# A change to a kernel

A Trainium2 kernel in raw Bass. Each change is traced through the code before it is run; then its result is given, and at the end why.

## The inputs

The reference program's inputs, by name, type and shape:

~~~text
L0_attn_hidden_states: float32 [8, 512, 128]
L0_attn_q_w: float32 [128, 128]
L0_attn_k_w: float32 [128, 128]
L0_attn_v_w: float32 [128, 128]
L0_attn_b_w: float32 [4, 128]
L0_attn_q_cw: float32 [128, 4]
L0_attn_k_cw: float32 [128, 4]
L0_attn_v_cw: float32 [128, 4]
L0_attn_fir_short_w: float32 [4, 32, 5]
L0_attn_fir_long_w: float32 [4, 32, 64]
L0_attn_mlp1_w: float32 [128, 144]
L0_attn_mlp1_b: float32 [128]
L0_attn_mlp2_w: float32 [4, 128]
L0_attn_mlp2_b: float32 [4]
L0_attn_logit_temp: float32 [1]
L0_attn_conv_res_logit: float32 [4]
L0_attn_norm_w: float32 [32]
L0_attn_o_w: float32 [128, 128]
L0_ffn_gate_w: float32 [8, 128]
L0_ffn_lb_bias: float32 [8]
L0_ffn_w1: float32 [8, 128, 128]
L0_ffn_w2: float32 [8, 128, 128]
L0_ffn_cfc: float32 [128, 128]
L0_ffn_cproj: float32 [128, 128]
L0_c: float32 [8, 128]
L0_wmod: float32 [128, 768]
L1_attn_Wq: float32 [128, 128]
L1_attn_bq: float32 [128]
L1_attn_Wk: float32 [128, 128]
L1_attn_bk: float32 [128]
L1_attn_Wv: float32 [128, 128]
L1_attn_bv: float32 [128]
L1_attn_Wo: float32 [128, 128]
L1_attn_bo: float32 [128]
L1_attn_Wt: float32 [128, 1]
L1_attn_bt: float32 [1]
L1_attn_Wg: float32 [128, 128]
L1_attn_bg: float32 [128]
L1_ffn_Wqkv: float32 [6, 128, 3072]
L1_ffn_q_scale: float32 [6, 64]
L1_ffn_k_scale: float32 [6, 64]
L1_ffn_Wo: float32 [6, 1024, 128]
L1_ffn_ln_g: float32 [6, 128]
L1_ffn_ln_b: float32 [6, 128]
L1_ffn_W1: float32 [6, 128, 682]
L1_ffn_b1: float32 [6, 682]
L1_ffn_W2: float32 [6, 341, 128]
L1_ffn_b2: float32 [6, 128]
L1_c: float32 [8, 128]
L1_wmod: float32 [128, 768]
~~~

## The kernel

This version passes the check below. Parts that the changes do not touch are left out, as marked.

~~~python
from contextlib import ExitStack
import concourse.bass as bass
from concourse import mybir
from concourse.alu_op_type import AluOpType as ALU
F32 = mybir.dt.float32
ACT = mybir.ActivationFunctionType
AX = mybir.AxisListType.X
ds = bass.ds
P = 128
NB = 8
T = 512
LN_EPS = 1e-5
H0, D0 = 4, 32
CH = 32
NCH = T // CH
FIR_S, FIR_L = 5, 64
PROB_FLOOR = 0.02
def semaphores(nc, ctx, names):
    return {n: ctx.enter_context(nc.semaphore(n)) for n in names.split()}
def end_of_body(nc, s):
    for h in s.values():
        nc.gpsimd.sem_clear(h)
    nc.all_engine_barrier()
def stage(nc, names, count, body):
    with ExitStack() as ctx:
        s = semaphores(nc, ctx, names)
        def once(i):
            with nc.Block() as block:
                body(block, i, s)
            end_of_body(nc, s)
        if count == 1:
            once(0)
        else:
            with nc.Fori(0, count) as i:
                once(i)
LN_SEMS = "ln_mean ln_xc ln_sq ln_var ln_log ln_rstd ln_norm ln_out "
def ln_tensor(pe, s, x, mean_w, sq, ps_mean, ps_var):
    pe.matmul(ps_mean, mean_w, x, start=True, stop=True).then_inc(s["ln_mean"], 1)
    pe.wait_ge(s["ln_sq"], 1)
    pe.matmul(ps_var, mean_w, sq, start=True, stop=True).then_inc(s["ln_var"], 1)
def ln_scalar(act, s, xc, sq, ps_var, rstd, eps):
    act.wait_ge(s["ln_xc"], 1)
    act.activation(sq, xc, ACT.Square).then_inc(s["ln_sq"], 1)
    act.wait_ge(s["ln_var"], 1)
    act.activation(rstd, ps_var, ACT.Ln, bias=eps).then_inc(s["ln_log"], 1)
    act.wait_ge(s["ln_log"], 1)
    act.activation(rstd, rstd, ACT.Exp, scale=-0.5).then_inc(s["ln_rstd"], 1)
def ln_vector(dve, s, x, xc, ps_mean, rstd, gain, shift, out):
    dve.wait_ge(s["ln_mean"], 1)
    dve.tensor_tensor(xc, x, ps_mean, ALU.subtract).then_inc(s["ln_xc"], 1)
    dve.wait_ge(s["ln_rstd"], 1)
    dve.wait_ge(s["ln_xc"], 1)
    dve.tensor_tensor(xc, xc, rstd, ALU.mult).then_inc(s["ln_norm"], 1)
    dve.wait_ge(s["ln_norm"], 1)
    dve.tensor_scalar(out, xc, gain, shift, ALU.mult, ALU.add).then_inc(s["ln_out"], 1)
def nested(nc, names, i, body):
    with ExitStack() as ctx:
        s = semaphores(nc, ctx, names)
        with nc.Block() as block:
            body(block, i, s)
        end_of_body(nc, s)
class Chain:
    def __init__(self, eng, sem):
        self.eng, self.sem, self.n = eng, sem, 0
    def __call__(self, ins):
        self.n += 1
        ins.then_inc(self.sem, 1)
        self.eng.wait_ge(self.sem, self.n)
def modulation_stage(nc, dram, consts, PS, MOD):
    with ExitStack() as ctx:
        def sb(n, shape):
            return ctx.enter_context(nc.sbuf_tensor("mod_" + n, shape, F32))
# ... lines 73 to 77 left out
            def _(sp):
                for l in range(2):
                    sp.dma_start(cT[l][:, :], dram[f"cT{l}"]).then_inc(s["c_in"], 16)
                    sp.dma_start(wm[l][:, :], dram[f"wmod{l}"]).then_inc(s["c_in"], 16)
                for tile, src in consts:
                    sp.dma_start(tile, src).then_inc(s["const_in"], 16)
                sp.wait_ge(s["const_in"], 16 * len(consts))
            @block.scalar
            def _(act):
                act.wait_ge(s["c_in"], 64)
                for l in range(2):
                    act.activation(cT[l][:, :], cT[l][:, :], ACT.Silu).then_inc(s["c_silu"], 1)
            @block.tensor
            def _(pe):
                pe.wait_ge(s["c_silu"], 2)
                for l in range(2):
                    for j in range(6):
                        mm = pe.matmul(PS[:, l, j * NB:(j + 1) * NB], wm[l][:, j * P:(j + 1) * P],
                                       cT[l][:, :], start=True, stop=True)
                    mm.then_inc(s["mod_ps"], 1)
# ... lines 98 to 113 left out
def delta_attention_stage(nc, dram, g, PS):
    X, MOD, eps, mean_w, ident = g.X, g.MOD0, g.eps, g.mean_w, g.ident
    with ExitStack() as ctx:
        def sb(n, shape):
            return ctx.enter_context(nc.sbuf_tensor("delta_" + n, shape, F32))
# ... lines 119 to 139 left out
        V = vpad[:, FIR_L - 1:]
# ... lines 141 to 143 left out
        U, WT, UA, S = sb("U", [P, T]), sb("WT", [P, T]), sb("UA", [P, CH]), sb("S", [P, D0])
        SH, LO, DE = sb("SH", [P, T]), sb("LO", [P, T]), sb("DE", [P, T])
# ... lines 146 to 151 left out
        def c3(a):
            return a.rearrange("p (n c) -> p n c", c=CH)
        def mask(j):
            return masks[:, j:j + 1, :].broadcast_to([P, NCH, CH])
        def setup(block, i, s):
            @block.sync
            def _(sp):
                for tile, src in loads:
                    sp.dma_start(tile, src).then_inc(s["w_in"], 16)
            @block.gpsimd
            def _(pool):
                pool.memset(vpad[:, 0:FIR_L - 1], 0.0).then_inc(s["pool_done"], 1)
                for j in range(3):
                    pool.memset(pad[j][:, 0:3], 0.0).then_inc(s["pool_done"], 1)
                pool.wait_ge(s["pool_done"], 4)
            @block.scalar
            def _(act):
                act.wait_ge(s["w_in"], 16 * len(loads))
                step = Chain(act, s["act_step"])
                step(act.activation(cres[:, :], cres[:, :], ACT.Sigmoid))
                step(act.activation(tscr[:, 0:1], ltemp[:, :], ACT.Abs))
                step(act.activation(tscr[:, 0:1], tscr[:, 0:1], ACT.Exp, scale=-1.0))
                step(act.activation(tscr[:, 0:1], tscr[:, 0:1], ACT.Ln, bias=1.0))
            @block.vector
            def _(dve):
                dve.wait_ge(s["act_step"], 4)
                step = Chain(dve, s["dve_step"])
                step(dve.scalar_tensor_tensor(tscr[:, 1:2], ltemp[:, :], 0.0, tscr[:, 0:1], ALU.max, ALU.add))
                step(dve.reciprocal(itemp[:, :], tscr[:, 1:2]))
        stage(nc, "w_in pool_done act_step dve_step", 1, setup)
        def body(block, b, s):
            xb = X[:, ds(b, 1), :].rearrange("p a t -> p (a t)")
            @block.tensor
            def _(pe):
# ... lines 186 to 192 left out
                def blocks(bank, a, c, done):
                    for n in range(NCH):
                        for h in range(H0):
                            r, f = slice(32 * h, 32 * h + 32), slice(CH * n, CH * n + CH)
                            mm = pe.matmul(PS[r, bank, f], a[r, f], c[r, f], start=True, stop=True,
                                           tile_position=(32 * h, 32 * h))
                    mm.then_inc(done, 1)
# ... lines 200 to 202 left out
                for lev in range(4):
# ... lines 204 to 206 left out
                    if lev < 3:
                        blocks(5, Zi, Y, s["mm_XY"])
                    else:
                        blocks(5, Y, Zi, s["mm_XY"])
                pe.wait_ge(s["inv_out"], 1)
# ... lines 212 to 317 left out
            def _(dve):
# ... lines 319 to 349 left out
                for lev in range(4):
# ... lines 351 to 355 left out
                    if lev < 3:
                        step(dve.tensor_tensor(Xi[:, :], Xi[:, :], PS[:, 5, :], ALU.subtract))
                    else:
                        dve.tensor_tensor(Zi[:, :], Zi[:, :], PS[:, 5, :], ALU.subtract).then_inc(s["inv_out"], 1)
                dve.memset(S[:, :], 0.0).then_inc(s["state"], 1)
                taps = [(SH, firs, FIR_S, k) for k in range(FIR_S)] + [(LO, firl, FIR_L, k) for k in range(FIR_L)]
                def tap():
                    if taps:
                        dst, f, K, k = taps.pop(0)
                        src = vpad[:, FIR_L - K + k:FIR_L - K + k + T]
                        if k == 0:
                            step(dve.tensor_scalar(dst[:, :], src, f[:, 0:1], None, ALU.mult))
                        else:
                            step(dve.scalar_tensor_tensor(dst[:, :], src, f[:, k:k + 1], dst[:, :],
                                                          ALU.mult, ALU.add))
# ... lines 371 to 397 left out
                def g4(a):
                    return a.rearrange("p (g k) -> p g k", k=4)
                def bc(a):
                    return a.rearrange("p (g k) -> p g k", k=1).broadcast_to([P, 16, 4])
# ... lines 402 to 431 left out
def experts_stage(nc, dram, g, PS):
    X, MOD, eps, mean_w, ident = g.X, g.MOD0, g.eps, g.mean_w, g.ident
    NE = 8
    with ExitStack() as ctx:
        def sb(n, shape):
            return ctx.enter_context(nc.sbuf_tensor("moe_" + n, shape, F32))
# ... lines 438 to 448 left out
        def setup(block, i, s):
            @block.sync
            def _(sp):
                for tile, src in loads:
                    sp.dma_start(tile, src).then_inc(s["w_in"], 16)
                sp.wait_ge(s["w_in"], 16 * len(loads))
        stage(nc, "w_in", 1, setup)
        def body(block, b, s):
            xb = X[:, ds(b, 1), :].rearrange("p a t -> p (a t)")
            @block.tensor
            def _(pe):
# ... lines 460 to 465 left out
                def up(e):
                    if e >= 2:
                        pe.wait_ge(s["act_relu"], e - 1)
                    pe.matmul(PS[:, 4 + e % 2, :], w1[:, e, :], hn[:, :], start=True, stop=True).then_inc(s["mm_up"], 1)
                def spread(e):
                    if e >= 2:
                        pe.wait_ge(s["hid_ready"], e - 1)
                    pe.matmul(PS[:, 6 + e % 2, :], esel[:, e, :], weT[:, :], start=True, stop=True).then_inc(s["mm_we"], 1)
                def down(e):
                    if e < NE:
                        pe.wait_ge(s["hid_ready"], e + 1)
                    else:
                        pe.wait_ge(s["act_sq"], e + 1)
                    rhs = hid[:, e % 2, :] if e < NE else act2[:, e % 2, :]
                    pe.matmul(PS[:, 1, :], w2[:, e, :], rhs, start=(e == 0), stop=(e == NE)).then_inc(s["mm_down"], 1)
                up(0)
# ... lines 482 to 545 left out
TOPK = T // 4
TAKEN = -1e30
GH = 2
NT = 4 * GH
NG = H1 // GH
COUNTS = 5
ACT_COUNTS = 2
AIM = TOPK - 4.3
Z0, SLOPE, REACH = 0.697, 0.313 * T, 0.8
def topk_attention_stage(nc, dram, g, PS):
    X, MOD, eps, mean_w, ident = g.X, g.MOD1, g.eps, g.mean_w, g.ident
    with ExitStack() as ctx:
        def sb(n, shape, dt=F32):
            return ctx.enter_context(nc.sbuf_tensor("topk_" + n, shape, dt))
# ... lines 560 to 569 left out
        NC_ = H1 * 4
# ... lines 571 to 573 left out
        S, E, W = sb("S", [P, 3 * NT, T]), sb("E", [P, 3 * NT, T]), sb("W", [P, 2 * NT, T])
# ... lines 575 to 579 left out
        PT = sb("PT", [P, 2, T])
        mod = sb("mod", [P, 6])
        def setup(block, i, s):
            @block.sync
            def _(sp):
                for tile, src in loads:
                    sp.dma_start(tile, src).then_inc(s["w_in"], 16)
                sp.wait_ge(s["w_in"], 16 * len(loads))
            @block.gpsimd
            def _(pool):
                pool.memset(Vt[:, :, :, D1:], 1.0).then_inc(s["ones"], 1)
                pool.wait_ge(s["ones"], 1)
                pool.memset(ones[:, :], 1.0).then_inc(s["ones"], 1)
                pool.wait_ge(s["ones"], 2)
        stage(nc, "w_in ones", 1, setup)
        def project(block, b, s):
# ... lines 596 to 651 left out
            def _(dve):
# ... lines 653 to 664 left out
                for j in range(2):
                    dve.wait_ge(s["norm_ready"], j + 1)
                    step(dve.tensor_scalar(qks[:, j, :], qks[:, j, :], 1e-12, None, ALU.max))
                    step(dve.reciprocal(qks[:, j, :], qks[:, j, :]))
                    sc = itemp[:, 1:2] if j == 0 else 1.0
                    dve.scalar_tensor_tensor(qk[:, j, :], qk[:, j, :], sc, qks[:, j, :], ALU.mult, ALU.mult)\
                       .then_inc(s["qk_norm"], 1)
# ... lines 672 to 680 left out
                def by_head(bank_cols):
                    return bank_cols.rearrange("p (t h) -> p h t", t=4)
# ... lines 683 to 692 left out
        def search(block, b, s):
            def S_(n):
                return S[:, n % (3 * NT), :]
            def E_(n):
                return E[:, n % (3 * NT), :]
            def W_(n):
                return W[:, n % (2 * NT), :]
            @block.tensor
            def _(pe):
                def score(n):
                    h, t = n // 4, n % 4
                    pe.wait_ge(s["q_ready"], h + 1)
                    if n >= 4:
                        pe.wait_ge(s["exp_ready"], n - 3)
                    pe.matmul(PS[:, n % 4, :], qm[:, h % 2, t * P:(t + 1) * P], qk[:, 1, :], start=True, stop=True)\
                      .then_inc(s["mm_score"], 1)
                def turn(n):
                    pe.wait_ge(s["p_ready"], n + 1)
                    if n >= 2:
                        pe.wait_ge(s["pT_ready"], n - 1)
                    for k in range(4):
                        mm = pe.transpose(PS[:, 4 + n % 2, k * P:(k + 1) * P], E_(n)[:, k * P:(k + 1) * P], ident[:, :])
                    mm.then_inc(s["mm_pT"], 1)
                def values(n):
                    gr, i = n // NT, n % NT
                    pe.wait_ge(s["pT_ready"], n + 1)
                    if i == 0 and gr >= 2:
                        pe.wait_ge(s["out_ready"], gr - 1)
                    for k in range(4):
                        mm = pe.matmul(PS[:, 6 + gr % 2, i * (D1 + 1):(i + 1) * (D1 + 1)],
                                       PT[:, n % 2, k * P:(k + 1) * P], Vt[:, k, n // 4, :],
                                       start=(k == 0), stop=(k == 3))
                    mm.then_inc(s["mm_pv"], 1)
# ... lines 726 to 744 left out
                def load(n):
                    act.wait_ge(s["mm_score"], n + 1)
                    if n >= 3 * NT:
                        act.wait_ge(s["w_ready"], n // NT - 2)
                        act.wait_ge(s["mm_pT"], n - 3 * NT + 1)
                    act.activation(S_(n), PS[:, n % 4, :], ACT.Copy).then_inc(s["s_ready"], 1)
                    act.activation(E_(n), PS[:, n % 4, :], ACT.Exp).then_inc(s["exp_ready"], 1)
                def count(n, k):
                    if n % NT == 0 and k:
                        act.wait_ge(s["t_ready%d" % k], n // NT)
                    act.wait_ge(s["s_ready"], n + 1)
                    if n - NT >= 2:
                        act.wait_ge(s["act_count%d" % k], n - NT - 1)
                    act.activation(junk[:, 2 * k + n % 2, :], S_(n), ACT.Sign, bias=tc[:, 0, n:n + 1], scale=-1.0,
                                   accum_out=signs[:, n:n + 1]).then_inc(s["act_count%d" % k], 1)
                def rest(n):
                    act.wait_ge(s["w_ready"], n // NT + 1)
                    act.activation(W_(n), W_(n), ACT.Exp).then_inc(s["u_ready"], 1)
                def turned(n):
                    act.wait_ge(s["mm_pT"], n + 1)
                    if n >= 2:
                        act.wait_ge(s["mm_pv"], n - 1)
                    act.activation(PT[:, n % 2, :], PS[:, 4 + n % 2, :], ACT.Copy).then_inc(s["pT_ready"], 1)
# ... lines 768 to 785 left out
                def mask_q(h):
                    if h >= 2:
                        pool.wait_ge(s["mm_score"], 4 * (h - 1))
                    pool.tensor_scalar(qm[:, h % 2, :], qk[:, 0, :], hm[:, h:h + 1], 1.0, ALU.mult, ALU.mult)\
                        .then_inc(s["q_ready"], 1)
# ... lines 791 to 800 left out
            def _(dve):
                step = Chain(dve, s["dve_step"])
                def gs(gr):
                    return slice(gr * NT, (gr + 1) * NT)
                def counted(gr, rnd):
                    return NT * (rnd if gr == 0 else COUNTS + (COUNTS - ACT_COUNTS) * (gr - 1) + rnd)
                def update(gr, k):
                    c = gs(gr)
                    if gr and k <= ACT_COUNTS:
                        dve.wait_ge(s["act_count%d" % (k - 1)], NT * gr)
                        step(dve.tensor_scalar(tc[:, 1, c], signs[:, c], -0.5, T / 2.0, ALU.mult, ALU.add))
                    else:
                        dve.wait_ge(s["dve_count"], counted(gr, k - (ACT_COUNTS if gr else 0)))
                    step(dve.tensor_scalar(up[:, c], tc[:, 1, c], AIM, None, ALU.is_ge))
                    step(dve.tensor_scalar(dn[:, c], tc[:, 1, c], AIM, None, ALU.is_lt))
                    def both(m):
                        return m[:, c].rearrange("p (a c) -> p a c", a=1).broadcast_to([P, 2, NT])
# ... lines 818 to 824 left out
                    if gr and k < ACT_COUNTS:
                        ins.then_inc(s["t_ready%d" % k], 1)
                    else:
                        step(ins)
                def count(gr, rnd):
                    before = counted(gr, rnd)
                    for n in range(gr * NT, (gr + 1) * NT):
                        dve.wait_ge(s["s_ready"], n + 1)
                        if before + n % NT >= 2:
                            dve.wait_ge(s["dve_count"], before + n % NT - 1)
                        yield n, dve.tensor_scalar(above[:, n % 2, :], S_(n), tc[:, 0, n:n + 1], 0.0, ALU.is_gt, ALU.add,
                                                   accum_out=tc[:, 1, n:n + 1]).then_inc(s["dve_count"], 1)
                def take(gr):
                    c = gs(gr)
                    if gr >= 2:
                        dve.wait_ge(s["p_ready"], NT * (gr - 1))
                    last = COUNTS - 1 - (ACT_COUNTS if gr else 0)
                    for n, _ in count(gr, last):
                        i = n % NT
# ... lines 844 to 887 left out
                def out(gr):
                    dve.wait_ge(s["mm_pv"], (gr + 1) * NT)
                    pv = PS[:, 6 + gr % 2, 0:NT * (D1 + 1)].rearrange("p (h t c) -> p h t c", t=4, c=D1 + 1)
                    if gr:
                        dve.wait_ge(s["out_ready"], gr)
                    rp = prec[:, :].rearrange("p (h t c) -> p h t c", t=4, c=1)
                    step(dve.reciprocal(rp, pv[:, :, :, D1:]))
                    dve.tensor_tensor(OUT[:, :, gr * GH:(gr + 1) * GH, :].rearrange("p t h c -> p h t c"),
                                      pv[:, :, :, 0:D1], rp.broadcast_to([P, GH, 4, D1]), ALU.mult)\
                       .then_inc(s["out_ready"], 1)
                for rnd in range(ACT_COUNTS):
                    for _ in count(0, rnd):
                        pass
                    update(0, rnd + 1)
                for _ in count(0, 2):
                    pass
                update(0, 3)
                for gr in range(NG):
                    if gr + 1 < NG:
                        update(gr + 1, 1)
                    if gr:
                        for _ in count(gr, 0):
                            pass
                        check(gr - 1)
                        update(gr, 3)
                    for _ in count(gr, 1 if gr else 3):
                        pass
                    if gr + 1 < NG:
                        update(gr + 1, 2)
                    if gr >= 2:
                        out(gr - 2)
                    update(gr, 4)
                    take(gr)
                check(NG - 1)
                out(NG - 2)
                out(NG - 1)
        def finish(block, b, s):
            xb = X[:, ds(b, 1), :].rearrange("p a t -> p (a t)")
            @block.tensor
            def _(pe):
                for t in range(4):
                    mm = pe.transpose(PS[:, 0, t * P:(t + 1) * P], OUT[:, t, :, :].rearrange("p h c -> p (h c)"), ident[:, :])
                mm.then_inc(s["mm_oT"], 1)
                pe.wait_ge(s["oT_ready"], 1)
                pe.matmul(PS[:, 1, :], w["Wo"][:, :], OT[:, :], start=True, stop=True).then_inc(s["mm_o"], 1)
            @block.scalar
            def _(act):
                act.wait_ge(s["mm_oT"], 1)
                act.activation(OT[:, :], PS[:, 0, :], ACT.Copy).then_inc(s["oT_ready"], 1)
            @block.vector
            def _(dve):
                step = Chain(dve, s["dve_step"])
                dve.wait_ge(s["mm_o"], 1)
                step(dve.scalar_tensor_tensor(xc[:, :], PS[:, 1, :], col["bo"][:, 0:1], hn[:, :], ALU.add, ALU.subtract))
                step(dve.tensor_tensor(xc[:, :], xc[:, :], gate[:, :], ALU.mult))
                step(dve.tensor_tensor(xc[:, :], xc[:, :], hn[:, :], ALU.add))
                step(dve.scalar_tensor_tensor(xb, xc[:, :], mod[:, 2:3], xb, ALU.mult, ALU.add))
        with nc.Fori(0, NB) as b:
            nested(nc, LN_SEMS + "mm_proj mm_v mm_ss mm_temp mean_ready qk_ready qk_sq gate_ready temp_sig norm_ready "
                   "qk_norm mm_kT kT_ready mm_C C_ready mm_CQ qcq_ready mm_mom var_ready sd_ready dve_step", b, project)
            nested(nc, "q_ready mm_score s_ready exp_ready act_count0 act_count1 t_ready1 dve_count rest_left max8 matched "
                   "bad_ready mm_bad slow w_ready u_ready p_ready mm_pT pT_ready mm_pv out_ready dve_step", b, search)
            nested(nc, "mm_oT oT_ready mm_o dve_step", b, finish)
DEPTH = 6
H2, D2 = 16, 64
WIN = 32
INNER = H2 * D2
NPAIR = H2 // 2
F_IN = P * 4 * 2 // 3
FC = -(-F_IN // P)
QK_SCALE = 8.0
V_BANK = (0, 0, 6, 4)
S_BANK = (0, 0, 6, 0)
def tower_stage(nc, dram, g, PS):
    X, XF, MOD, eps, mean_w, ident = g.X, g.XF, g.MOD1, g.eps, g.mean_w, g.ident
    with ExitStack() as ctx:
        def sb(n, shape):
            return ctx.enter_context(nc.sbuf_tensor("tower_" + n, shape, F32))
        wqkv, wrot = sb("wqkv", [P, 3 * INNER]), sb("wrot", [P, 2 * INNER])
        wo, w1, w2 = sb("wo", [P, NPAIR, P]), sb("w1", [P, 2 * FC, P]), sb("w2", [P, FC, P])
        b1, cols = sb("b1", [P, DEPTH, 2 * FC]), sb("cols", [P, DEPTH, 7])
        lb1, lcol = sb("lb1", [P, 2 * FC]), sb("lcol", [P, 7])
        tab = sb("tab", [P, 4, T])
        sel2, hsel = sb("sel2", [P, 2]), sb("hsel", [H2, NPAIR, P])
        bias = sb("bias", [P, 2, 2 * WIN])
        xs, xm, xc, sq, rstd = (sb(n, [P, T]) for n in ("xs", "xm", "xc", "sq", "rstd"))
        V = sb("V", [P, 4, INNER])
        QT, KT = sb("QT", [P, NPAIR, T]), sb("KT", [P, NPAIR, WIN + T])
        qc, qsq, t1, t2 = (sb(n, [P, 2, T]) for n in ("qc", "qsq", "t1", "t2"))
        rn, rkT = sb("rn", [P, 4, 2, H2]), sb("rkT", [H2, T])
        SC = sb("SC", [P, 2, INNER])
        PB = sb("PB", [P, 2, H2, WIN + P])
        OT = sb("OT", [P, NPAIR, T])
        mx, ssum, rsum = sb("mx", [P, 2, H2]), sb("ssum", [P, 2, H2]), sb("rsum", [P, 2, H2])
        mod = sb("mod", [P, 6])
        hg = [sb("hg%d" % j, [P, T])[:, :] for j in range(FC - 2)] + [SC[:, 0, 0:T], SC[:, 0, T:2 * T]]
        def setup(block, i, s):
            loads = [(b1[:, :, :], dram["f_b1"]), (cols[:, :, :], dram["f_cols"]), (sel2[:, :], dram["sel2"]),
                     (hsel[:, :, :], dram["hsel"]), (bias[:, :, :], dram["winmask"])]
            @block.sync
            def _(sp):
                for tile, src in loads:
                    sp.dma_start(tile, src).then_inc(s["w_in"], 16)
                sp.wait_ge(s["w_in"], 16 * len(loads))
            @block.gpsimd
            def _(pool):
                zero = (xs[64:128, 0:1], xm[64:128, 0:1], PB[:, :, :, :], KT[:, :, 0:WIN])
                for n, tile in enumerate(zero):
                    pool.memset(tile, 0.0).then_inc(s["pool_done"], 1)
                    pool.wait_ge(s["pool_done"], n + 1)
        stage(nc, "w_in pool_done", 1, setup)
        def enter(block, b, s):
            xb = X[:, ds(b, 1), :].rearrange("p a t -> p (a t)")
            xf = XF[:, ds(b, 1), :].rearrange("p a t -> p (a t)")
            @block.tensor
            def _(pe):
                ln_tensor(pe, s, xb, mean_w[:, :], sq[:, :], PS[:, 0, :], PS[:, 1, :])
            @block.scalar
            def _(act):
                ln_scalar(act, s, xc[:, :], sq[:, :], PS[:, 1, :], rstd[:, :], eps[:, 0:1])
            @block.vector
            def _(dve):
                step = Chain(dve, s["dve_step"])
                step(dve.tensor_copy(mod[:, :], MOD[:, ds(b, 1), :].rearrange("p a j -> p (a j)")))
                ln_vector(dve, s, xb, xc[:, :], PS[:, 0, :], rstd[:, :], mod[:, 4:5], mod[:, 3:4], xf)
        stage(nc, LN_SEMS + "dve_step", NB, enter)
        def load_layer(block, l, s):
            @block.sync
            def _(sp):
                def from_layer(name, tile):
                    src = dram[name][ds(l, 1)]
                    sp.dma_start(tile, src.rearrange("a p c -> p (a c)")).then_inc(s["layer_in"], 16)
                from_layer("f_Wqkv", wqkv[:, :])
                src = dram["f_Wqkv"][ds(l, 1), :, 0:2 * INNER].rearrange("a p (g z c) -> p (a g) z c", z=2, c=D2 // 2)
                dst = wrot[:, :].rearrange("p (g z c) -> p g z c", z=2, c=D2 // 2)
                for z in range(2):
                    sp.dma_start(dst[:, :, z, :], src[:, :, 1 - z, :]).then_inc(s["layer_in"], 16)
                from_layer("f_Wo", wo[:, :, :].rearrange("p a c -> p (a c)"))
                from_layer("f_W1", w1[:, :, :].rearrange("p a c -> p (a c)"))
                from_layer("f_W2", w2[:, :, :].rearrange("p a c -> p (a c)"))
                sp.dma_start(tab[:, :, :], dram["rotary"]).then_inc(s["tab_in"], 16)
                sp.wait_ge(s["layer_in"], 16 * 6)
            @block.vector
            def _(dve):
                dve.tensor_copy(lb1[:, :], b1[:, ds(l, 1), :].rearrange("p a j -> p (a j)")).then_inc(s["col_ready"], 1)
                dve.tensor_copy(lcol[:, :], cols[:, ds(l, 1), :].rearrange("p a j -> p (a j)")).then_inc(s["col_ready"], 1)
                dve.wait_ge(s["col_ready"], 2)
                dve.wait_ge(s["tab_in"], 16)
                for j in range(4):
                    dve.tensor_scalar(tab[:, j, :], tab[:, j, :], lcol[:, 3 + j:4 + j], None, ALU.mult)\
                       .then_inc(s["col_ready"], 1)
        def layer(block, s, xf, mlp_xf):
            if xf is not None:
                xf_lo, xf_hi = xf[0:64, :], xf[64:128, 0:T - 1]
            def mlp_mean(pe):
                pe.matmul(PS[:, 7, :], mean_w[:, :], xm[:, :], start=True, stop=True).then_inc(s["ln_mean"], 1)
            def mlp_var(pe):
                pe.wait_ge(s["ln_sq"], 1)
                pe.matmul(PS[:, 7, :], mean_w[:, :], sq[:, :], start=True, stop=True).then_inc(s["ln_var"], 1)
            def mlp_in(pe, j):
                pe.wait_ge(s["ln_out"], 1)
                if j:
                    pe.wait_ge(s["gelu_ready"], j)
                pe.matmul(PS[:, 0, :], w1[:, FC + j, :], xc[:, :], start=True, stop=True).then_inc(s["mm_gate"], 1)
                if j:
                    pe.wait_ge(s["h_ready"], j)
                pe.matmul(PS[:, 1, :], w1[:, j, :], xc[:, :], start=True, stop=True).then_inc(s["mm_val"], 1)
            def mlp_out(pe, j):
                pe.wait_ge(s["h_ready"], j + 1)
                mm = pe.matmul(PS[:, 7, :], w2[:, j, :], hg[j], start=(j == 0), stop=(j == FC - 1))
                if j == FC - 1:
                    mm.then_inc(s["mm_mlp"], 1)
            @block.tensor
            def _(pe):
                if xf is None:
                    mlp_mean(pe)
                    mlp_var(pe)
                    for j in range(FC):
                        mlp_in(pe, j)
                        mlp_out(pe, j)
                    return
                if mlp_xf is not None:
                    mlp_mean(pe)
                pe.wait_ge(s["xs_ready"], 2)
                def v_half(n):
                    if n in (2, 3):
                        pe.wait_ge(s["v_ready"], n - 1)
                    t, c = n // 2, 2 * INNER + n % 2 * 512
                    pe.matmul(PS[:, V_BANK[n // 2] + n % 2, :], xs[:, t * P:(t + 1) * P], wqkv[:, c:c + 512],
                              start=True, stop=True).then_inc(s["mm_v"], 1)
                for p in range(NPAIR):
                    for j in range(2):
                        c = slice(j * INNER + p * P, j * INNER + (p + 1) * P)
                        if p:
                            pe.wait_ge(s["qc_ready"], 2 * (p - 1) + j + 1)
                        pe.matmul(PS[:, 2 + j, :], wqkv[:, c], xs[:, :], start=True, stop=True).then_inc(s["mm_q"], 1)
                        if p:
                            pe.wait_ge(s["t2_ready"], 2 * (p - 1) + j + 1)
                        pe.matmul(PS[:, 4 + j, :], wrot[:, c], xs[:, :], start=True, stop=True).then_inc(s["mm_qr"], 1)
                    if p:
                        norms_of(pe, s, p - 1)
                    if mlp_xf is not None:
                        if p == 0:
                            mlp_var(pe)
                        if 2 <= p <= FC + 1:
                            mlp_in(pe, p - 2)
                        if 4 <= p <= FC + 3:
                            mlp_out(pe, p - 4)
                norms_of(pe, s, NPAIR - 1)
                for n in range(4):
                    v_half(n)
                pe.wait_ge(s["rn_ready"], 1)
                if mlp_xf is not None:
                    pe.wait_ge(s["x_out"], 1)
                for t in range(4):
                    mm = pe.transpose(PS[0:H2, 7, t * P:(t + 1) * P], rn[:, t, 1, :], ident[:, :])
                mm.then_inc(s["mm_rkT"], 1)
                pe.wait_ge(s["rkT_ready"], 1)
                for p in range(NPAIR):
                    if p >= 2:
                        pe.wait_ge(s["kt_ready"], p - 1)
                    pe.matmul(PS[:, 2 + p % 2, :], hsel[:, p, :], rkT[:, :], start=True, stop=True).then_inc(s["mm_rk"], 1)
                pe.wait_ge(s["kt_ready"], NPAIR)
                pe.wait_ge(s["qt_ready"], 2 * NPAIR)
                def scores(t):
                    if t % 2:
                        pe.wait_ge(s["sc_scaled"], 2 if t == 1 else 4)
                    elif t:
                        pe.wait_ge(s["v_ready"], 6)
                    for g, w in [(g, w) for g in range(NPAIR) for w in range(4)]:
                        for h in (2 * g, 2 * g + 1):
                            r = slice(64 * (h % 2), 64 * (h % 2) + 64)
                            c0 = t * P + w * WIN
                            mm = pe.matmul(PS[32 * w:32 * w + 32, S_BANK[t] + h % 2, (h // 2) * 64:(h // 2) * 64 + 64],
                                           QT[r, h // 2, c0:c0 + WIN], KT[r, h // 2, c0:c0 + 2 * WIN],
                                           start=True, stop=True, tile_position=(64 * (h % 2), 32 * w))
                    mm.then_inc(s["mm_sc"], 1)
                def values(t):
                    pe.wait_ge(s["pt_ready"], 8 * (t + 1))
                    pe.wait_ge(s["v_ready"], 2 if t == 0 else 8)
                    if t >= 2:
                        pe.wait_ge(s["ot_ready"], 2 * (t - 1))
                    for h in range(H2):
                        x, hc = (h % 2) * 8 + h // 2, slice(h * D2, (h + 1) * D2)
                        out = PS[64 * (h % 2):64 * (h % 2) + 64, 2 + 2 * (t % 2) + h // 8, (h // 2 % 4) * P:(h // 2 % 4 + 1) * P]
                        mm = pe.matmul(out, V[:, t, hc], PB[:, t % 2, x, WIN:], start=True, stop=(t == 0),
                                       tile_position=(0, 64 * (h % 2)))
                        if t:
                            mm = pe.matmul(out, V[P - WIN:P, t - 1, hc], PB[P - WIN:P, t % 2, x, 0:P],
                                           start=False, stop=True, tile_position=(P - WIN, 64 * (h % 2)))
                        if h % 8 == 7:
                            mm.then_inc(s["mm_pv"], 1)
                scores(0)
                for n in range(4, 8):
                    v_half(n)
                scores(1)
                scores(2)
                values(0)
                scores(3)
                for t in range(1, 4):
                    values(t)
                pe.wait_ge(s["ot_ready"], 8)
                for p in range(NPAIR):
                    mm = pe.matmul(PS[:, 6, :], wo[:, p, :], OT[:, p, :], start=(p == 0), stop=(p == NPAIR - 1))
                mm.then_inc(s["mm_o"], 1)
            def mlp_rstd(act):
                act.wait_ge(s["ln_var"], 1)
                act.activation(rstd[:, :], PS[:, 7, :], ACT.Ln, bias=eps[:, 0:1]).then_inc(s["ln_log"], 1)
                act.wait_ge(s["ln_log"], 1)
                act.activation(rstd[:, :], rstd[:, :], ACT.Exp, scale=-0.5).then_inc(s["ln_rstd"], 1)
            def mlp_square(act):
                act.wait_ge(s["ln_xc"], 1)
                act.activation(sq[:, :], xc[:, :], ACT.Square).then_inc(s["ln_sq"], 1)
            def mlp_gelu(act, j):
                act.wait_ge(s["mm_gate"], j + 1)
                act.activation(hg[j], PS[:, 0, :], ACT.Gelu, bias=lb1[:, FC + j:FC + j + 1])\
                   .then_inc(s["gelu_ready"], 1)
            @block.scalar
            def _(act):
                if xf is None:
                    mlp_square(act)
                    mlp_rstd(act)
                    for j in range(FC):
                        mlp_gelu(act, j)
                    return
                def v_copy(n):
                    act.wait_ge(s["mm_v"], n + 1)
                    act.activation(V[:, n // 2, (n % 2) * 512:(n % 2 + 1) * 512], PS[:, V_BANK[n // 2] + n % 2, :],
                                   ACT.Copy).then_inc(s["v_ready"], 1)
                if mlp_xf is not None:
                    mlp_square(act)
                for p in range(NPAIR):
                    for j in range(2):
                        n = 2 * p + j
                        act.wait_ge(s["mm_q"], n + 1)
                        if p:
                            act.wait_ge(s["t1_ready"], n - 1)
                        act.activation(qc[:, j, :], PS[:, 2 + j, :], ACT.Copy).then_inc(s["qc_ready"], 1)
                        act.wait_ge(s["qc_ready"], n + 1)
                        if p:
                            act.wait_ge(s["mm_ss"], n - 1)
                        act.activation(qsq[:, j, :], qc[:, j, :], ACT.Square).then_inc(s["qsq_ready"], 1)
                    if mlp_xf is not None and p == 0:
                        mlp_rstd(act)
                    if mlp_xf is not None and 2 <= p <= FC + 1:
                        mlp_gelu(act, p - 2)
                act.wait_ge(s["mm_ss"], 2 * NPAIR)
                act.activation(rn[:, :, :, :].rearrange("p t z h -> p (t z h)"), PS[:, 6, 0:128], ACT.Sqrt)\
                   .then_inc(s["norm_ready"], 1)
                for n in range(4):
                    v_copy(n)
                act.wait_ge(s["mm_rkT"], 1)
                act.activation(rkT[:, :], PS[0:H2, 7, :], ACT.Copy).then_inc(s["rkT_ready"], 1)
                def turned(t):
                    for j in range(2):
                        act.wait_ge(s["mm_pv"], 2 * t + j + 1)
                        act.activation(OT[:, 4 * j:4 * j + 4, t * P:(t + 1) * P],
                                       PS[:, 2 + 2 * (t % 2) + j, :].rearrange("p (a c) -> p a c", a=4), ACT.Copy)\
                           .then_inc(s["ot_ready"], 1)
                def exp(t):
                    act.wait_ge(s["sc_ready"], t + 1)
                    act.activation(SC[:, t % 2, :], SC[:, t % 2, :], ACT.Exp).then_inc(s["exp_ready"], 1)
                for n in range(4, 8):
                    v_copy(n)
                exp(0)
                exp(1)
                exp(2)
                turned(0)
                exp(3)
                turned(1)
                turned(2)
                turned(3)
            def heads(a):
                return a.rearrange("p (g k) -> p g k", k=2 * WIN)
            def spread(a):
                return a.rearrange("p (g k) -> p g k", k=1)
            @block.gpsimd
            def _(pool):
                if xf is None:
                    return
                for p in range(NPAIR):
                    for j in range(2):
                        n = 2 * p + j
                        pool.wait_ge(s["t1_ready"], n + 1)
                        pool.wait_ge(s["t2_ready"], n + 1)
                        dst = QT[:, p, :] if j == 0 else KT[:, p, WIN:]
                        pool.tensor_tensor(dst, t1[:, j, :], t2[:, j, :], ALU.add).then_inc(s["qt_ready"], 1)
                def less_max(t):
                    pool.wait_ge(s["mx_ready"], t + 1)
                    sc = heads(SC[:, t % 2, :])
                    pool.tensor_tensor(sc, sc, spread(mx[:, t % 2, :]).broadcast_to([P, H2, 2 * WIN]), ALU.subtract)\
                        .then_inc(s["sc_ready"], 1)
                def over_sum(t):
                    pool.wait_ge(s["sum_ready"], t + 1)
                    sc = heads(SC[:, t % 2, :])
                    pool.tensor_tensor(sc, sc, spread(rsum[:, t % 2, :]).broadcast_to([P, H2, 2 * WIN]), ALU.mult)\
                        .then_inc(s["prob_ready"], 1)
                less_max(0)
                over_sum(0)
                less_max(1)
                less_max(2)
                over_sum(1)
                over_sum(2)
                less_max(3)
                over_sum(3)
            def mlp_center(dve):
                dve.wait_ge(s["ln_mean"], 1)
                dve.tensor_tensor(xc[:, :], xm[:, :], PS[:, 7, :], ALU.subtract).then_inc(s["ln_xc"], 1)
            def mlp_norm(dve):
                dve.wait_ge(s["ln_rstd"], 1)
                dve.wait_ge(s["ln_xc"], 1)
                dve.tensor_tensor(xc[:, :], xc[:, :], rstd[:, :], ALU.mult).then_inc(s["ln_norm"], 1)
                dve.wait_ge(s["ln_norm"], 1)
                dve.tensor_scalar(xc[:, :], xc[:, :], lcol[:, 0:1], lcol[:, 1:2], ALU.mult, ALU.add).then_inc(s["ln_out"], 1)
            def mlp_product(dve, j):
                dve.wait_ge(s["gelu_ready"], j + 1)
                dve.wait_ge(s["mm_val"], j + 1)
                dve.scalar_tensor_tensor(hg[j], PS[:, 1, :], lb1[:, j:j + 1], hg[j], ALU.add, ALU.mult)\
                   .then_inc(s["h_ready"], 1)
            def mlp_add(dve):
                dve.wait_ge(s["mm_mlp"], 1)
                dve.scalar_tensor_tensor(mlp_xf, PS[:, 7, :], lcol[:, 2:3], mlp_xf, ALU.add, ALU.add).then_inc(s["x_out"], 1)
            @block.vector
            def _(dve):
                step = Chain(dve, s["dve_step"])
                if xf is None:
                    mlp_center(dve)
                    mlp_norm(dve)
                    for j in range(FC):
                        mlp_product(dve, j)
                    mlp_add(dve)
                    return
                dve.tensor_copy(xs[0:64, :], xf_lo).then_inc(s["xs_ready"], 1)
                dve.tensor_copy(xs[64:128, 1:T], xf_hi).then_inc(s["xs_ready"], 1)
                if mlp_xf is not None:
                    mlp_center(dve)
                for p in range(NPAIR):
                    for j in range(2):
                        n = 2 * p + j
                        dve.wait_ge(s["qc_ready"], n + 1)
                        if p:
                            dve.wait_ge(s["qt_ready"], n - 1)
                        dve.tensor_tensor(t1[:, j, :], qc[:, j, :], tab[:, 2 * j, :], ALU.mult).then_inc(s["t1_ready"], 1)
                        dve.wait_ge(s["mm_qr"], n + 1)
                        dve.tensor_tensor(t2[:, j, :], PS[:, 4 + j, :], tab[:, 2 * j + 1, :], ALU.mult)\
                           .then_inc(s["t2_ready"], 1)
                    if mlp_xf is not None:
                        if p == 1:
                            mlp_norm(dve)
                        elif 2 <= p <= FC + 1:
                            mlp_product(dve, p - 2)
                        elif p == FC + 3:
                            mlp_add(dve)
                dve.wait_ge(s["norm_ready"], 1)
                flat_rn = rn[:, :, :, :].rearrange("p t z h -> p (t z h)")
                step(dve.tensor_scalar(flat_rn, flat_rn, 1e-12, None, ALU.max))
                dve.reciprocal(flat_rn, flat_rn).then_inc(s["rn_ready"], 1)
                for p in range(NPAIR):
                    dve.wait_ge(s["mm_rk"], p + 1)
                    dve.wait_ge(s["qt_ready"], 2 * p + 2)
                    dve.tensor_tensor(KT[:, p, WIN:], KT[:, p, WIN:], PS[:, 2 + p % 2, :], ALU.mult).then_inc(s["kt_ready"], 1)
                def front(t):
                    dve.wait_ge(s["mm_sc"], t + 1)
                    if t >= 2:
                        dve.wait_ge(s["pt_ready"], 8 * (t - 1))
                    for j in range(2):
                        dve.tensor_tensor(heads(SC[:, t % 2, 512 * j:512 * j + 512]), heads(PS[:, S_BANK[t] + j, :]),
                                          spread(rn[:, t, 0, 8 * j:8 * j + 8]).broadcast_to([P, 8, 2 * WIN]),
                                          ALU.mult).then_inc(s["sc_scaled"], 1)
                    dve.wait_ge(s["sc_scaled"], 2 * t + 2)
                    sc = heads(SC[:, t % 2, :])
                    mk = bias[:, min(t, 1):min(t, 1) + 1, :].broadcast_to([P, H2, 2 * WIN])
                    step(dve.scalar_tensor_tensor(sc, sc, QK_SCALE, mk, ALU.mult, ALU.add))
                    dve.tensor_reduce(mx[:, t % 2, :], sc, AX, ALU.max).then_inc(s["mx_ready"], 1)
                def sums(t):
                    dve.wait_ge(s["exp_ready"], t + 1)
                    step(dve.tensor_reduce(ssum[:, t % 2, :], heads(SC[:, t % 2, :]), AX, ALU.add))
                    dve.reciprocal(rsum[:, t % 2, :], ssum[:, t % 2, :]).then_inc(s["sum_ready"], 1)
                def turned(t):
                    dve.wait_ge(s["prob_ready"], t + 1)
                    if t >= 2:
                        dve.wait_ge(s["mm_pv"], 2 * (t - 1))
                    for w in range(4):
                        rows, cols_w = slice(WIN * w, WIN * w + WIN), slice(WIN * w + WIN, WIN * w + 2 * WIN)
                        sc = SC[rows, t % 2, :].rearrange("p (x k) -> p x k", k=2 * WIN)
                        dve.transpose(PB[rows, t % 2, :, cols_w], sc[:, :, WIN:]).then_inc(s["pt_ready"], 1)
                        before = slice((WIN * w - WIN) % P, (WIN * w - WIN) % P + WIN)
                        dst = PB[before, t % 2, :, cols_w if w else slice(0, WIN)]
                        dve.transpose(dst, sc[:, :, 0:WIN]).then_inc(s["pt_ready"], 1)
                front(0)
                sums(0)
                front(1)
                turned(0)
                front(2)
                sums(1)
                turned(1)
                sums(2)
                front(3)
                turned(2)
                sums(3)
                turned(3)
                dve.wait_ge(s["mm_o"], 1)
                dve.tensor_tensor(xf, xf, PS[:, 6, :], ALU.add).then_inc(s["x_mid"], 1)
                dve.wait_ge(s["x_mid"], 1)
                dve.tensor_copy(xm[0:64, :], xf_lo).then_inc(s["xm_ready"], 1)
                dve.tensor_copy(xm[64:128, 1:T], xf_hi).then_inc(s["xm_ready"], 1)
        def norms_of(pe, s, p):
            cols6 = PS[:, 6, 0:128].rearrange("p (t z y g) -> p t z y g", t=4, z=2, y=2)
            for j in range(2):
                pe.wait_ge(s["qsq_ready"], 2 * p + j + 1)
                for t in range(4):
                    mm = pe.matmul(cols6[:, t, j, :, p], qsq[:, j, t * P:(t + 1) * P], sel2[:, :], start=True, stop=True)
                mm.then_inc(s["mm_ss"], 1)
        names = LN_SEMS + ("xs_ready mm_v v_ready mm_q mm_qr qc_ready qsq_ready mm_ss t1_ready t2_ready qt_ready "
                           "norm_ready rn_ready mm_rkT rkT_ready mm_rk kt_ready mm_sc sc_scaled mx_ready sc_ready exp_ready sum_ready prob_ready "
                           "pt_ready mm_pv ot_ready mm_o x_mid mm_gate mm_val gelu_ready h_ready "
                           "mm_mlp xm_ready x_out dve_step")
        later = XF[:, 1:, :]
        def first(block, b, s):
            layer(block, s, XF[:, 0, :], None)
        def middle(block, b, s):
            layer(block, s, later[:, ds(b, 1), :].rearrange("p a t -> p (a t)"),
                  XF[:, ds(b, 1), :].rearrange("p a t -> p (a t)"))
        def last(block, b, s):
            layer(block, s, None, XF[:, NB - 1, :])
        with nc.Fori(0, DEPTH) as l:
            nested(nc, "layer_in tab_in col_ready", l, load_layer)
            stage(nc, names, 1, first)
            stage(nc, names, NB - 1, middle)
            stage(nc, names, 1, last)
        def leave(block, b, s):
            xb = X[:, ds(b, 1), :].rearrange("p a t -> p (a t)")
            xf = XF[:, ds(b, 1), :].rearrange("p a t -> p (a t)")
            @block.vector
            def _(dve):
                step = Chain(dve, s["dve_step"])
                step(dve.tensor_copy(mod[:, :], MOD[:, ds(b, 1), :].rearrange("p a j -> p (a j)")))
                step(dve.scalar_tensor_tensor(xb, xf, mod[:, 5:6], xb, ALU.mult, ALU.add))
        stage(nc, "dve_step", NB, leave)
class Globals:
    pass
def build(nc, dram, out):
    with ExitStack() as ctx:
        def sb(n, shape):
            return ctx.enter_context(nc.sbuf_tensor(n, shape, F32))
        g = Globals()
        g.X = sb("X", [P, NB, T])
        g.MOD0, g.MOD1 = sb("MOD0", [P, NB, 6]), sb("MOD1", [P, NB, 6])
        g.eps = sb("eps", [P, 4])
        g.mean_w, g.ident = sb("mean_w", [P, P]), sb("ident", [P, P])
        PS = ctx.enter_context(nc.psum_tensor("PS", [P, 8, 512], F32))
        consts = [(g.X[:, :, :], dram["x"]), (g.eps[:, :], dram["eps"]), (g.mean_w[:, :], dram["mean_w"]),
                  (g.ident[:, :], dram["ident"])]
        modulation_stage(nc, dram, consts, PS, (g.MOD0, g.MOD1))
# ... lines 1402 to 1406 left out
        def store(block, i, s):
            @block.sync
            def _(sp):
                sp.dma_start(out, g.X[:, :, :]).then_inc(s["out_done"], 16)
                sp.wait_ge(s["out_done"], 16)
        stage(nc, "out_done", 1, store)
def shape_constants(np):
    f = np.float32
    c = {"ident": np.eye(P, dtype=f), "mean_w": np.full((P, P), 1.0 / P, f)}
    c["eps"] = np.tile(np.array([LN_EPS, 1e-6, 0, 0], f), (P, 1))
# ... lines 1417 to 1422 left out
    c["masks"] = np.tile(np.stack(m, 1), (H0, 1, 1)).astype(f)
# ... lines 1424 to 1457 left out
    c["rotary"] = np.tile(np.stack([z.T for z in tabs], 1), (2, 1, 1)).astype(f)
    e = np.arange(8)
    c["tri8"] = np.tile((e[None, :] < e[:, None]).astype(f), (P, 1, 1))
    c["esel"] = np.tile(np.eye(8, dtype=f)[:, :, None], (1, 1, P))
    c["t_blk8"] = (i[:, None] // D1 == i[None, :] // D1).astype(f)
    c["rank"] = np.tile(np.arange(8, dtype=f), (P, 1))
    c["hm"] = (i[:, None] // D1 == np.arange(H1)[None, :]).astype(f)
    return c
def kernel(**inputs):
# ... lines 1467 to 1469 left out
    def col(a, rep=1):
        return np.repeat(a.reshape(-1), rep).reshape(-1, 1)
# ... lines 1472 to 1481 left out
    h["mlp1s"] = np.tile(np.concatenate([a["mlp1_w"].T[P:], np.zeros((16, P), np.float32)]), (4, 1))
    h["mlp1b"], h["mlp2T"] = col(a["mlp1_b"]), a["mlp2_w"].T
    h["mlp2b"] = np.tile(a["mlp2_b"], (P, 1))
    h["ltemp"], h["cres"] = col(a["logit_temp"], P), col(a["conv_res_logit"], D0)
    h["normw"] = np.tile(a["norm_w"], H0).reshape(P, 1)
# ... lines 1487 to 1489 left out
    h["gate_wT"], h["lb_bias"] = m["gate_w"].T, np.tile(m["lb_bias"], (P, 1))
# ... lines 1491 to 1495 left out
    h["t_bt"], h["t_bv"] = col(t["bt"], P), np.tile(t["bv"], (P, 1))
# ... lines 1497 to 1499 left out
    def chunked(v, axis):
        fill = [(0, 0)] * v.ndim
        fill[axis] = (0, FC * P - F_IN)
        return np.pad(v, fill)
# ... lines 1504 to 1509 left out
    h["f_cols"] = np.stack([u["ln_g"], u["ln_b"], u["b2"]] + [np.tile(z, (1, 2)) for z in
# ... lines 1511 to 1513 left out
    for n, v in h.items():
        arrays["in_" + n] = np.ascontiguousarray(v)
        dram[n] = nc.dram_tensor("in_" + n, v.shape, F32, kind="ExternalInput").ap()
    out = nc.dram_tensor("out", (P, NB, T), F32, kind="ExternalOutput").ap()
# ... lines 1518 to 1521 left out
~~~

## The check

Each version is built for the chip and then run in the instruction-level simulator with its race detector on. The run must end, and the outputs must be finite and agree with the reference within bounds. A version can fail by a data race, a semaphore race, a deadlock, NaN or inf, wrong values, a read of memory that it has not written, or a refusal by the build. The simulator fills memory that was never written with NaN and refuses most reads of bytes that still belong to an earlier tile.

## Change 1, to the kernel above

~~~diff
--- before.py
+++ after.py
@@ -1094,14 +1094,16 @@
                         if 4 <= p <= FC + 3:
                             mlp_out(pe, p - 4)
                 norms_of(pe, s, NPAIR - 1)
-                for n in range(4):
-                    v_half(n)
+                v_half(0)
+                v_half(1)
                 pe.wait_ge(s["rn_ready"], 1)
                 if mlp_xf is not None:
                     pe.wait_ge(s["x_out"], 1)
                 for t in range(4):
                     mm = pe.transpose(PS[0:H2, 7, t * P:(t + 1) * P], rn[:, t, 1, :], ident[:, :])
                 mm.then_inc(s["mm_rkT"], 1)
+                v_half(2)
+                v_half(3)
                 pe.wait_ge(s["rkT_ready"], 1)
                 for p in range(NPAIR):
                     if p >= 2:
@@ -1112,8 +1114,8 @@
                 def scores(t):
                     if t % 2:
                         pe.wait_ge(s["sc_scaled"], 2 if t == 1 else 4)
-                    elif t:
-                        pe.wait_ge(s["v_ready"], 6)
+                    else:
+                        pe.wait_ge(s["v_ready"], 6 if t else 4)
                     for g, w in [(g, w) for g in range(NPAIR) for w in range(4)]:
                         for h in (2 * g, 2 * g + 1):
                             r = slice(64 * (h % 2), 64 * (h % 2) + 64)
@@ -1194,10 +1196,12 @@
                 act.wait_ge(s["mm_ss"], 2 * NPAIR)
                 act.activation(rn[:, :, :, :].rearrange("p t z h -> p (t z h)"), PS[:, 6, 0:128], ACT.Sqrt)\
                    .then_inc(s["norm_ready"], 1)
-                for n in range(4):
-                    v_copy(n)
+                v_copy(0)
+                v_copy(1)
                 act.wait_ge(s["mm_rkT"], 1)
                 act.activation(rkT[:, :], PS[0:H2, 7, :], ACT.Copy).then_inc(s["rkT_ready"], 1)
+                v_copy(2)
+                v_copy(3)
                 def turned(t):
                     for j in range(2):
                         act.wait_ge(s["mm_pv"], 2 * t + j + 1)
~~~

### Trace

1. Hunks in diff order.
 - PE, after `norms_of(pe, s, NPAIR - 1)`: the loop of four `v_half` calls becomes `v_half(0)`, `v_half(1)`. Banks 0 and 1, semaphore `mm_v`.
 - PE, after the bank 7 transposes and `mm_rkT`: `v_half(2)`, `v_half(3)` are issued before the `rkT_ready` wait. Banks 0 and 1, waits on `v_ready`.
 - PE, `scores`: the even branch becomes `pe.wait_ge(s["v_ready"], 6 if t else 4)`, so t=0 gains a wait for 4.
 - ACT, after the Sqrt into `rn`: only `v_copy(0)` and `v_copy(1)` remain there.
 - ACT, after the `rkT` copy: `v_copy(2)`, `v_copy(3)`. They read banks 0 and 1, write `V[:, 1, ...]` and increment `v_ready`.

2. Bank map. `V_BANK = (0, 0, 6, 4)` with `V_BANK[n // 2] + n % 2` gives n=0..7 the banks 0, 1, 0, 1, 6, 7, 4, 5. `S_BANK = (0, 0, 6, 0)` puts scores t=0, 1, 3 in banks 0 and 1, and t=2 in banks 6 and 7. The transposes use bank 7, and the `hsel` matmuls use banks 2 and 3.

3. First hunk: are banks 0 and 1 free at `v_half(0)`? Their earlier users are `mlp_in` matmuls, read by `mlp_gelu` (bank 0) and `mlp_product` (bank 1). F_IN = 341 and FC = 3, so `mlp_in` runs at p=2, 3, 4 and `mlp_out` at p=4, 5, 6. `mlp_out(2)` has `pe.wait_ge(s["h_ready"], j + 1)`, a wait for 3. The third product itself waited for `gelu_ready` 3, so all reads of both banks ended before p=7. In `first`, `mlp_xf` is None and nothing used the banks in that body. In `last`, `xf is None` returns before these lines.

4. Second hunk, counts by hand. `v_half(0)` and `v_half(1)` raise `mm_v` to 1 and 2. ACT's `v_copy(0)` waits for `mm_v` 1 and raises `v_ready` to 1; `v_copy(1)` does the same at 2. PE waits for `rn_ready`, and for `x_out` in the middle bodies, then transposes into bank 7. `v_half(2)` runs `pe.wait_ge(s["v_ready"], n - 1)` for 1, so bank 0 was read out by `v_copy(0)`. `v_half(3)` waits for 2, so bank 1 was read out by `v_copy(1)`. `mm_v` then reaches 3 and 4.

5. Could the moved pair form a cycle? ACT, after `v_copy(1)`, waits for `mm_rkT` 1. PE raises that after `rn_ready` (DVE, from `norm_ready`, which ACT raised before `v_copy(0)`) and after `x_out` (DVE at p=6, before its `norm_ready` wait). Neither depends on `v_copy(2)`. PE then needs `v_ready` 2 for `v_half(3)`, which precedes ACT's `mm_rkT` wait. ACT's rkT copy raises `rkT_ready` without needing `mm_v` 3. `v_copy(2)` and `v_copy(3)` need `mm_v` 3 and 4, raised on PE ahead of its own `rkT_ready` wait. Every edge points backward in some queue, so no ring exists here.

6. Do neighbours collide in a bank? While ACT reads `PS[0:H2, 7, :]` for rkT, PE may run `v_half(2)` and `v_half(3)` in banks 0 and 1, then stops at `rkT_ready`. While ACT then reads banks 0 and 1, PE writes banks 2 and 3, and DVE reads banks 2 and 3 for `KT`. The Trainium skill's PSUM page puts the hazard at two engines in the same bank and quadrant; these sets are disjoint. PE refilling bank 2 at p=2 still waits for `kt_ready` 1, which the diff leaves alone.

7. What depended on the old ACT order? Formerly the rkT copy followed `v_copy(3)` on ACT, so PE's `rkT_ready` wait covered all four bank reads. Now `rkT_ready` vouches for `v_copy(0)` and `v_copy(1)` only. The question is which later PE write to banks 0 and 1 needs the other two: `scores(0)` is the next writer. The `kt_ready` and `qt_ready` waits in front of it say nothing about `v_copy(2)` or `v_copy(3)`. The third hunk supplies the cover: with t=0, `t % 2` is 0, so the else branch waits for `v_ready` 4, raised by `v_copy(3)` on completion. ACT is a strict FIFO according to the PSUM page, and the four increments all come from that queue, so 4 can be met only by the first four copies.

8. Can the new wait for 4 stall? Only `v_copy(0..3)` are needed, with `mm_v` up to 4, all issued by PE earlier. `v_copy(4)` needs `v_half(4)`, issued after `scores(0)`, so `v_ready` cannot pass 4 earlier either. For t=2 the expression still gives 6, the count after `v_copy(4)` and `v_copy(5)` empty banks 6 and 7. For t=1 and t=3 the odd branch keeps `sc_scaled` 2 and 4, set after DVE read scores 0 and 1.

9. `v_half(4..7)` after `scores(0)`: bank 6 held the norms, read before `rn_ready`; bank 7 held rkT, read before `rkT_ready`; banks 4 and 5 were read by DVE into `t2`, covered by PE's wait for `qt_ready` 16. These waits still precede on PE.

10. Readers of `V`. `values(0)` waits for `v_ready` 2 and reads `V[:, 0, hc]` only, written by `v_copy(0)` and `v_copy(1)`. `values(1)` onward wait for 8, reading `V[:, t]` and `V[P - WIN:P, t - 1]`. `exp(0)` still follows `v_copy(7)` in ACT's queue, and its `sc_ready` chain starts at `mm_sc` without needing an ACT instruction placed behind it.

11. Operands, shapes and start flags are unchanged. Each `v_half` keeps `start=True, stop=True` over a whole bank, so no partial sum in banks 0 or 1 is open across the move. `hg[1]` and `hg[2]` live in `SC[:, 0]`; `front(0)` writes there after `mm_sc`, which follows PE's `x_out` wait as before. `xs` and `wqkv` are not rewritten within the body.

12. Weighing: the riskiest access is the `scores(0)` write to banks 0 and 1 while ACT could still be copying V halves 2 and 3, since `rkT_ready` no longer covers them. It is closed by `pe.wait_ge(s["v_ready"], 6 if t else 4)`. The second risk, overwriting halves 0 and 1, is closed by the `n in (2, 3)` wait in `v_half`. No cycle, no ambiguous count and no changed value was found, so the forecast is that the version passes.

Verdict before the run: it passes the check (chance of passing: 96 in 100).

### Result

The version passed the check.

## Why change 1 passed

A near version failed with a data race:

~~~text
PsumBankConflict: PSUM bank conflict (core 0): PE WRITE(PS) and the earlier Activation READ(PS) both use PSUM bank 0, partitions 0-31, and nothing orders them: the earlier instruction is Activation instruction #3595 and engine PE is only synchronized with Activation instructions through #3594.
Prior Instruction I-8827 : ACT Activation wait:S[mm_v]>=3 out=[dt.float32@tower_V_set+1024:[[4096, 128], [1, 512]]] in=[dt.float32@PS_set:[[4096, 128], [1, 512]], 0, 1, 0] func=ActivationFunctionType.Copy  update:S[v_ready]++1
[cut]
~~~

From that version to this one:

~~~diff
--- before.py
+++ after.py
@@ -1115,6 +1115,6 @@
                     if t % 2:
                         pe.wait_ge(s["sc_scaled"], 2 if t == 1 else 4)
-                    elif t:
-                        pe.wait_ge(s["v_ready"], 6)
+                    else:
+                        pe.wait_ge(s["v_ready"], 6 if t else 4)
                     for g, w in [(g, w) for g in range(NPAIR) for w in range(4)]:
                         for h in (2 * g, 2 * g + 1):
~~~

`scores(0)` writes banks 0 and 1 (`S_BANK[0]` is 0, plus `h % 2`), the banks that `v_copy(2)` and `v_copy(3)` read. Before the change both copies preceded the rkT copy on ACT, so PE's `pe.wait_ge(s["rkT_ready"], 1)` covered them. Now they follow it, and neither `kt_ready` nor `qt_ready` shows that they are done.

The line that keeps this right is `pe.wait_ge(s["v_ready"], 6 if t else 4)`: 4 is raised only by `v_copy(3)`, and `v_half(4)` is issued after `scores(0)`, so no later copy can supply the count.

The near version has `elif t:` there, so t=0 waits for no `v_ready`. Its message names an Activation read waiting on `mm_v` 3 and writing `tower_V` from element 1024, which is `v_copy(2)` on bank 0. PE is ordered only through #3594, likely the rkT copy; the PE write is likely the first `scores(0)` matmul (bank 0, partitions 0-31), as that instruction is cut.

The rule is stated by the message, and the Trainium skill's PSUM page says the same of two engines in one bank and quadrant. `v_half(2)` and `v_half(3)` stay guarded by `pe.wait_ge(s["v_ready"], n - 1)`. Behaviour on a chip: not run.

The trace in hindsight. The forecast was right. Step 7 decided it: `rkT_ready` now vouches only for `v_copy(0)` and `v_copy(1)`, and the new wait for 4 covers the other two. Recounted: FC is 3, the bank list is 0, 1, 0, 1, 6, 7, 4, 5, `mm_v` reaches 4 before `scores(0)`, and `qt_ready` reaches 16. The pass bears out the no-cycle finding of steps 5 and 8 in the simulator, and the near version's race confirms that the access ranked riskiest in step 12 needs its line. No step rested on left-out lines.

To carry over. When PSUM evacuations move behind the instruction whose semaphore used to cover them, find the next writer of those banks and check that a wait in front of it still covers them, as here one on the evacuations' own count, with a value that only they can supply.
